# A change to a kernel

A Trainium2 kernel in Tile for eight cores. Each change is traced through the code before it is run; then its result is given, and at the end why.

## The inputs

From the reference program:

~~~python
kernel_name = 'mk_conv_preact_d2_conv_nhwc384_r4_37ca4e'
~~~

The reference program's inputs, by name, type and shape, before any split over the cores:

~~~text
x: bfloat16 [32, 56, 56, 96]
L0_conv_qkv_w: bfloat16 [288, 96]
L0_conv_qkv_b: bfloat16 [288]
L0_conv_proj_w: bfloat16 [96, 96]
L0_conv_proj_b: bfloat16 [96]
L0_conv_rel_table: bfloat16 [169, 12]
~~~

## The kernel

This version passes the check below.

~~~python
import numpy as np
import ml_dtypes
from concourse import bass, mybir
from concourse.libnrt import PhysicalAddress
from concourse.replica_groups import (
    get_dma_mask_from_physical,
    logical_to_physical_core_id,
)
BF = mybir.dt.bfloat16
F32 = mybir.dt.float32
AF = mybir.ActivationFunctionType
AL = mybir.AluOpType
ET = mybir.EngineType
NIMG = 4
TOK = 3136
SCALE = 8.0 ** -0.5
TINY = 1e-30
def input_shard_spec():
    return {"x": (("core_a", "core_b", "hbm"), None, None, None)}
def _constants():
    bf = ml_dtypes.bfloat16
    ident = np.eye(128, dtype=np.float32)
    flip = np.zeros((49, 128), np.float32)
    for kf in range(49):
        flip[kf, 48 - kf] = 1.0
        flip[kf, 64 + 48 - kf] = 1.0
    band = np.zeros((96, 2, 96), np.float32)
    for n, cnt in enumerate((1, 5)):
        for c in range(96):
            band[max(0, c - 10): min(96, c + 10), n, c] = cnt
    grp = np.zeros((96, 96), np.float32)
    for c in range(96):
        for e in range(96):
            if c // 3 == e // 3:
                grp[c, e] = 1.0
    qmask = np.zeros((96, 4), np.float32)
    for c in range(96):
        qmask[c, (c // 8) % 4] = 1.0
    perm = np.zeros((96, 4, 96), np.float32)
    for w in range(2):
        for hp in range(2):
            for h2 in range(6):
                for d in range(8):
                    perm[(2 * h2 + hp) * 8 + d, w * 2 + hp, h2 * 16 + w * 8 + d] = 1.0
    low = np.arange(7) < 4
    rowid = np.repeat(low, 7)
    colid = np.tile(low, 7)
    maskm = np.zeros((128, 4, 2, 49), np.float32)
    for kind in range(4):
        for pr in range(2):
            for w in range(2):
                m = np.ones((49, 49), bool)
                if kind >= 2:
                    m &= rowid[:, None] == rowid[None, :]
                if kind % 2 == 1 and pr == 1 and w == 1:
                    m &= colid[:, None] == colid[None, :]
                maskm[w * 64: w * 64 + 49, kind, pr, :] = m
    big = np.zeros((128, 1224), np.float32)
    big[:, 0:128] = ident
    big[0:49, 128:256] = flip
    big[0:96, 256:448] = band.reshape(96, 192)
    big[0:96, 448:832] = perm.reshape(96, 384)
    big[:, 832:1224] = maskm.reshape(128, 392)
    sml = np.zeros((128, 388), np.float32)
    sml[0:96, 0:96] = grp
    sml[0:96, 96:100] = qmask
    for m in range(3):
        for p in range(128):
            sml[p, 100 + m * 96: 196 + m * 96] = grp[(m * 128 + p) % 96]
    return big.astype(bf), sml
def kernel(tc, ins, outs):
    nc = tc.nc
    x, out = ins["x"], outs[0]
    with (
        tc.sbuf_pool(name="const", bufs=1) as cp,
        tc.sbuf_pool(name="work", bufs=2) as wp,
        tc.psum_pool(name="ps", bufs=1) as pp,
        tc.tile_pool(name="dr", bufs=1, space=bass.MemoryType.DRAM) as dr,
    ):
        land = [dr.tile([7, 56, 56, 96], BF, name=f"land{i}") for i in range(NIMG)]
        with tc.collective(
            replica_groups=[list(range(8))],
            shared_outs=[t[:] for t in land],
            sems=NIMG,
        ) as cc:
            _body(tc, nc, ins, x, out, cp, wp, pp, land, cc)
def _body(tc, nc, ins, x, out, cp, wp, pp, land, cc):
    pe, act, dve, pool = nc.tensor, nc.scalar, nc.vector, nc.gpsimd
    def psm(shape, dt, name):
        return pp.tile(shape, dt, name=name, tag="m", bufs=3)
    act.preload_act_table_set("natural_log_exp_and_others")
    def load_image(i):
        xw = wp.tile([112, 2688], BF, name="xw")
        v = xw[:].rearrange("(r h) f -> r h f", h=2)
        for r0, n, src in ((0, 53, 3), (53, 3, 0)):
            rows = x[i, src: src + n]
            nc.sync.dma_start(out=v[r0: r0 + n, 0, :], in_=rows[:, 3:31, :].rearrange("r c k -> r (c k)"))
            nc.sync.dma_start(out=v[r0: r0 + n, 1, 0:2400], in_=rows[:, 31:56, :].rearrange("r c k -> r (c k)"))
            nc.sync.dma_start(out=v[r0: r0 + n, 1, 2400:2688], in_=rows[:, 0:3, :].rearrange("r c k -> r (c k)"))
        return xw
    xws = {0: load_image(0)}
    warm = cp.tile([128, 512], BF, name="warm")
    dve.memset(warm[:], 0.0)
    def heat(n, t=None):
        if t is None:
            t = psm([128, 512], F32, "pheat")
        f = t[:]
        nd = len(f.shape)
        if nd == 3:
            f = f.rearrange("p a b -> p (a b)")
        for _ in range(n):
            pe.matmul(f, warm[:, 0: f.shape[0]], warm[:, 0: f.shape[1]], start=True, stop=True)
    heat(24)
    big_a, sml_a = _constants()
    big = cp.tile([128, 1224], BF, name="big")
    nc.scalar.dma_start(out=big[:], in_=nc.inline_tensor(big_a, name="k_big")[:, :])
    wraw = cp.tile([96, 4, 96], BF, name="wraw")
    nc.scalar.dma_start(out=wraw[:, 0:3, :], in_=ins["L0_conv_qkv_w"].rearrange("(t o) i -> o t i", t=3))
    nc.scalar.dma_start(out=wraw[:, 3, :], in_=ins["L0_conv_proj_w"][:, :])
    sml = cp.tile([128, 388], F32, name="sml")
    nc.scalar.dma_start(out=sml[:], in_=nc.inline_tensor(sml_a, name="k_sml")[:, :])
    brow = cp.tile([4, 96], BF, name="brow")
    nc.scalar.dma_start(out=brow[0:3, :], in_=ins["L0_conv_qkv_b"].rearrange("(t o) -> t o", t=3))
    nc.scalar.dma_start(out=brow[3:4, :], in_=ins["L0_conv_proj_b"].rearrange("(u o) -> u o", u=1))
    biasf = cp.tile([49, 588], BF, name="biasf")
    tab = ins["L0_conv_rel_table"]
    tap = tab[:, :]
    for ky in range(7):
        src = bass.AP(tensor=tap.tensor, offset=tap.offset + ky * 156, ap=[[12, 7], [156, 7], [1, 84]])
        (nc.sync if ky % 2 else nc.scalar).dma_start(
            out=biasf[ky * 7: ky * 7 + 7, :].rearrange("p (y f) -> p y f", y=7), in_=src)
    ident, flip, perm = big[:, 0:128], big[0:49, 128:256], big[0:96, 448:832]
    band = big[0:96, 256:448].rearrange("p (n c) -> p n c", n=2)
    maskm = big[:, 832:1224].rearrange("p (k r q) -> p k r q", k=4, r=2)
    grp, qmask = sml[0:96, 0:96], sml[0:96, 96:100]
    grp3 = sml[:, 100:388].rearrange("p (m c) -> p m c", m=3)
    ones = cp.tile([112, 1], BF, name="ones")
    dve.memset(ones[:], 1.0)
    epsc = cp.tile([96, 1], F32, name="epsc")
    dve.memset(epsc[:], 1e-5)
    tinyc = cp.tile([128, 1], F32, name="tinyc")
    dve.memset(tinyc[:], TINY)
    braw = cp.tile([96, 4], F32, name="braw")
    brb = cp.tile([96, 4], BF, name="brb")
    pbr = psm([96, 4], BF, "pbr")
    pe.transpose(pbr[:], brow[:], ident[0:4, 0:4])
    dve.tensor_copy(brb[:], pbr[:])
    dve.tensor_copy(braw[:], pbr[:])
    wt = cp.tile([96, 4, 96], BF, name="wt")
    pw = psm([96, 4, 96], BF, "pw")
    for t in range(4):
        pe.transpose(pw[:, t, :], wraw[:, t, :], ident[0:96, 0:96])
    dve.tensor_copy(wt[:], pw[:])
    wpj = cp.tile([96, 4, 96], BF, name="wpj")
    pw2 = psm([96, 4, 96], F32, "pw2")
    for t in range(4):
        pe.matmul(pw2[:, t, :], perm[:, t * 96: t * 96 + 96], wt[:, 3, :], start=True, stop=True)
    dve.tensor_copy(wpj[:], pw2[:])
    qb = cp.tile([96, 1], F32, name="qb")
    dve.tensor_scalar(qb[:], braw[:, 0:1], SCALE, None, AL.mult)
    pb = cp.tile([96, 1], F32, name="pb")
    pw3 = psm([96, 1], F32, "pw3")
    pe.matmul(pw3[:], wt[:, 3, :], brb[:, 2:3], start=True, stop=True)
    dve.tensor_tensor(pb[:], pw3[:], braw[:, 3:4], AL.add)
    eb0 = cp.tile([128, 588], BF, name="eb0")
    for lo, hi in ((0, 300), (300, 588)):
        pb_ = psm([128, 300], F32, "pbias")
        pe.matmul(pb_[:, 0: hi - lo], flip, biasf[:, lo:hi], start=True, stop=True)
        act.activation(eb0[:, lo:hi], pb_[:, 0: hi - lo], AF.Exp)
    eb = cp.tile([128, 4, 3, 2, 4, 49], BF, name="eb")
    eb0v = eb0[:].rearrange("p (q g j) -> p g j q", g=3, j=4)
    for kind in range(4):
        for pr in range(2):
            for g in range(3):
                dve.tensor_tensor(
                    eb[:, kind, g, pr, :, :],
                    eb0v[:, g],
                    maskm[:, kind, pr, :].unsqueeze(1).to_broadcast([128, 4, 49]),
                    AL.mult,
                )
    kts = [cp.tile([96, 16, 64], BF, name=f"kt{n}") for n in range(2)]
    vbs = [cp.tile([128, 8, 12, 2, 9], BF, name=f"vb{n}") for n in range(2)]
    pbuf = [cp.tile([128, 1176 + 16], BF, name=f"pb{n}") for n in range(3)]
    xn2s = [cp.tile([96, 32 * 112 + 16], BF, name=f"xn2_{n}") for n in range(1)]
    xsqs = [cp.tile([96, 32 * 112 + 16], BF, name=f"xsq_{n}") for n in range(1)]
    ssqs = [cp.tile([96, TOK + 16], BF, name=f"ssq_{n}") for n in range(1)]
    x1s = [cp.tile([96, TOK + 16], BF, name=f"x1_{n}") for n in range(2)]
    for t in kts:
        pool.memset(t[:], 0.0)
    for t in vbs:
        pool.memset(t[:], 0.0)
        pool.memset(t[0:64, :, :, 0, 8:9], 1.0)
        pool.memset(t[64:128, :, :, 1, 8:9], 1.0)
    for t in pbuf:
        pool.memset(t[:, 1176:], 1.0)
    for t in xn2s + xsqs:
        pool.memset(t[:, 32 * 112:], 0.0)
        v = t[:, 0: 32 * 112].rearrange("p (c h r) -> p c h r", h=2, r=56)
        pool.memset(v[:, 0:2, 0, :], 0.0)
        pool.memset(v[:, 30:32, 1, :], 0.0)
    a2 = cp.tile([96, 31 * 112], F32, name="a2")
    a4 = cp.tile([96, 29 * 112], F32, name="a4")
    b5 = cp.tile([96, TOK + 16], BF, name="b5")
    p2 = cp.tile([96, 31 * 112], BF, name="p2")
    for t in ssqs + x1s + [b5]:
        pool.memset(t[:, TOK:], 0.0)
    def rstd_of(mv, name):
        st = wp.tile([96, 4], F32, name=name)
        dve.tensor_copy(st[:, 0:2], mv)
        dve.tensor_tensor(st[:, 2:3], st[:, 0:1], st[:, 0:1], AL.mult)
        dve.tensor_tensor(st[:, 2:3], st[:, 1:2], st[:, 2:3], AL.subtract)
        dve.tensor_scalar(st[:, 2:3], st[:, 2:3], 0.0, None, AL.max)
        act.activation(st[:, 2:3], st[:, 2:3], AF.Ln, bias=epsc[:])
        act.activation(st[:, 2:3], st[:, 2:3], AF.Exp, scale=-0.5)
        dve.scalar_tensor_tensor(st[:, 3:4], st[:, 0:1], -1.0, st[:, 2:3], AL.mult, AL.mult)
        return st
    xts, xns, qms, st8 = {}, {}, {}, {}
    def prep(i):
        xw = xws.pop(i)
        if i + 1 < NIMG:
            xws[i + 1] = load_image(i + 1)
        x2 = wp.tile([112, 2688], BF, name="x2", bufs=1)
        if i == 0:
            dve.tensor_tensor(x2[:], xw[:], xw[:], AL.mult)
        xt = wp.tile([96, TOK], BF, name="xt")
        for e in range(4):
            pt = psm([96, 7, 112], BF, "pt")
            for f in range(7):
                j = 7 * e + f
                pe.transpose(pt[:, f, :], xw[:, j * 96: j * 96 + 96], ident[0:112, 0:112])
            src = pt[:].rearrange("p f (a b h) -> p h a b f", a=8, b=7)
            dst = xt[:].rearrange("p (a e b f) -> p e a b f", a=8, e=8, b=7)
            dve.tensor_copy(dst[:, e], src[:, 0])
            act.copy(dst[:, 4 + e], src[:, 1])
            if i > 0:
                f = slice(e * 672, e * 672 + 672)
                pool.tensor_tensor(x2[:, f], xw[:, f], xw[:, f], AL.mult)
            yield
        ps = psm([128, 2, 3], F32, "pstat")
        for k, t in ((0, xw), (1, x2)):
            for m in range(3):
                for j in range(7):
                    a = (j * 3 + m) * 128
                    pe.matmul(ps[:, k, m: m + 1], t[:, a: a + 128], ones[:], start=j == 0, stop=j == 6)
        s1 = wp.tile([128, 2, 3], F32, name="s1")
        dve.tensor_scalar(s1[:], ps[:], 1.0 / 9408.0, None, AL.mult)
        yield
        pg = psm([96, 2], F32, "pg")
        for m in range(3):
            pe.matmul(pg[:], grp3[:, m, :], s1[:, :, m], start=m == 0, stop=m == 2)
        st = rstd_of(pg[:], "st1")
        yield
        xn = wp.tile([96, TOK + 16], BF, name="xn")
        pool.memset(xn[:, TOK:], 0.0)
        dve.tensor_scalar(xn[:, 0:TOK], xt[:], st[:, 2:3], st[:, 3:4], AL.mult, AL.add)
        xts[i], xns[i] = xt, xn
        yield
    def qkv(i, ch):
        xn = xns[i]
        hq = 3 if i * 4 + ch < 5 else 1
        t0 = ch * 784
        qt = wp.tile([96, 784], BF, name="qt")
        qm = wp.tile([96, 4, 784], BF, name="qm")
        kt = kts[ch % 2]
        vb = vbs[ch % 2]
        vc = wp.tile([128, 8, 96], BF, name="vc")
        qms[i, ch] = qm
        for n in range(2):
            pq = psm([96, 392], F32, "pq")
            heat(hq, pq)
            pe.matmul(pq[:], wt[:, 0, :], xn[:, t0 + n * 392: t0 + n * 392 + 392], start=True, stop=True)
            dve.tensor_scalar(qt[:, n * 392: n * 392 + 392], pq[:], SCALE, qb[:], AL.mult, AL.add)
            yield
            pv = psm([128, 4, 96], F32, "pv")
            heat(hq, pv)
            for pr in range(4):
                for w in range(2):
                    a = t0 + ((n * 4 + pr) * 2 + w) * 49
                    pe.matmul(pv[w * 64: w * 64 + 64, pr, :], xn[:, a: a + 64], wt[:, 2, :], start=True, stop=True)
            act.copy(vc[:, n * 4: n * 4 + 4, :], pv[:])
            yield
            pk = psm([96, 392], F32, "pk")
            heat(hq, pk)
            pe.matmul(pk[:], wt[:, 1, :], xn[:, t0 + n * 392: t0 + n * 392 + 392], start=True, stop=True)
            act.copy(kt[:, n * 8: n * 8 + 8, 0:49], pk[:].rearrange("p (w q) -> p w q", w=8))
            yield
        vcv = vc[:].rearrange("p r (h d) -> p r h d", d=8)
        pool.tensor_copy(vb[0:49, :, :, 0, 0:8], vcv[0:49])
        pool.tensor_copy(vb[64:113, :, :, 1, 0:8], vcv[64:113])
        for j in range(4):
            dve.tensor_scalar(qm[:, j, :], qt[:], qmask[:, j: j + 1], None, AL.mult)
            if j == 1:
                yield
        yield
    live = {}
    def scores(s):
        i, ch, half, grpn = s // 16, s // 4 % 4, s // 2 % 2, s % 2
        kt, qm = kts[ch % 2], qms[i, ch]
        pt_ = pbuf[s % len(pbuf)]
        pt4 = pt_[:, 0:1176].rearrange("p (g r j q) -> p g r j q", g=3, r=2, j=4)
        sg = [pp.tile([128, 2, 4, 49], F32, name="sg", bufs=3) for _ in range(3)]
        for pr in range(2):
            for g in range(3):
                for w in range(2):
                    win = half * 8 + (grpn * 2 + pr) * 2 + w
                    pe.matmul(
                        sg[g][w * 64: w * 64 + 64, pr, :, :],
                        kt[32 * g: 32 * g + 32, win, :],
                        qm[32 * g: 32 * g + 32, :, win * 49: win * 49 + 49],
                        start=True, stop=True,
                    )
        for g in range(3):
            act.activation(pt4[:, g], sg[g][:], AF.Exp)
        kind = (2 if ch == 3 and half == 1 else 0) + grpn
        ebk = eb[:, kind].rearrange("p g r j q -> p (g r j q)")
        dve.tensor_tensor(pt_[:, 0:1176], pt_[:, 0:1176], ebk, AL.mult)
    def values(s):
        ch, half, grpn = s // 4 % 4, s // 2 % 2, s % 2
        vb, pt_ = vbs[ch % 2], pbuf[s % len(pbuf)]
        if grpn == 0:
            live["po"] = pp.tile([128, 4, 6, 2, 9], F32, name="po", bufs=2)
        po = live["po"]
        for pr in range(2):
            for h in range(12):
                g, j = divmod(h, 4)
                hp, h2 = h % 2, h // 2
                o = g * 392 + pr * 196 + j * 49
                pe.matmul(
                    po[hp * 64: hp * 64 + 64, grpn * 2 + pr, h2, :, :],
                    pt_[:, o: o + 64],
                    vb[:, half * 4 + grpn * 2 + pr, h, :, :],
                    start=True, stop=True,
                )
        if grpn == 1:
            rz = wp.tile([128, 4, 6, 2], F32, name="rz")
            dve.reciprocal(rz[:], po[:, :, :, :, 8])
            on = wp.tile([128, 4, 96], BF, name="on")
            dve.tensor_tensor(
                on[:].rearrange("p r (h w d) -> p (r h w) d", h=6, w=2),
                po[:].rearrange("p r h w d -> p (r h w) d")[:, :, 0:8],
                rz[:].rearrange("p r h w -> p (r h w)").unsqueeze(2).to_broadcast([128, 48, 8]),
                AL.mult,
            )
            live["on"] = on
    def turn(s):
        on = live["on"]
        ptr = psm([96, 4, 2, 64], BF, "ptr")
        for pr in range(4):
            pe.transpose(ptr[:, pr, :, :], on[:, pr, :], ident)
        ot = wp.tile([96, 2, 4, 49], BF, name="ot")
        act.copy(ot[:].rearrange("p h r q -> p r h q"), ptr[:, :, :, 0:49])
        live["ot"] = ot
    def project(s):
        i, arow = s // 16, s % 16 // 2
        xt, ot = xts[i], live["ot"]
        x1 = x1s[i % 2]
        if arow == 0:
            st8[i] = wp.tile([96, 8, 6], F32, name="bns")
        px = psm([96, 56, 7], F32, "px")
        pxv = px[:].rearrange("p (r w f) b -> p w r b f", r=4, w=2)
        xtv = xt[:].rearrange("p (a r w q) -> p a w r q", a=8, r=4, w=2)
        for w in range(2):
            for hp in range(2):
                pe.matmul(pxv[:, w], wpj[:, w * 2 + hp, :], ot[:, hp], start=hp == 0, stop=False)
            pe.matmul(pxv[:, w], ident[0:96, 0:96], xtv[:, arow, w], start=False, stop=True)
        x1v = x1[:, 0:TOK].rearrange("p (j h r) -> p j h r", h=2, r=56)
        rr = slice(arow * 7, arow * 7 + 7)
        act.activation(x1v[:, :, 1, rr], px[:, 25:53, :], AF.Identity, bias=pb[:])
        dve.tensor_scalar(x1v[:, 3:28, 0, rr], px[:, 0:25, :], pb[:], None, AL.add)
        dve.tensor_scalar(x1v[:, 0:3, 0, rr], px[:, 53:56, :], pb[:], None, AL.add)
        dve.bn_stats(st8[i][:, arow, :], px[:].rearrange("p c b -> p (c b)"))
    obs = {}
    def local(i):
        x1, stats = x1s[i % 2], st8[i]
        last = i == NIMG - 1
        mv = wp.tile([96, 4], F32, name="mv")
        dve.bn_aggr(mv[:, 0:2], stats[:])
        dve.tensor_tensor(mv[:, 0:1], mv[:, 0:1], pb[:], AL.add)
        dve.tensor_tensor(mv[:, 2:3], mv[:, 0:1], mv[:, 0:1], AL.mult)
        dve.tensor_tensor(mv[:, 1:2], mv[:, 1:2], mv[:, 2:3], AL.add)
        dve.tensor_scalar(mv[:, 2:4], mv[:, 0:2], 1.0 / 3.0, None, AL.mult)
        pg = psm([96, 2], F32, "pg")
        pe.matmul(pg[:], grp, mv[:, 2:4], start=True, stop=True)
        st = rstd_of(pg[:], "st2")
        yield
        xn2, xsq, ssq = xn2s[0], xsqs[0], ssqs[0]
        dve.tensor_scalar(xn2[:, 2 * 112: 30 * 112], x1[:, 0:TOK], st[:, 2:3], st[:, 3:4], AL.mult, AL.add)
        v = xn2[:, 0: 32 * 112].rearrange("p (c h r) -> p c h r", h=2, r=56)
        dve.tensor_copy(v[:, 30:32, 0, :], v[:, 2:4, 1, :])
        dve.tensor_copy(v[:, 0:2, 1, :], v[:, 28:30, 0, :])
        if last:
            dve.tensor_tensor(xsq[:, 0: 32 * 112], xn2[:, 0: 32 * 112], xn2[:, 0: 32 * 112], AL.mult)
            staps = [(xn2, k) for k in range(5)]
            dtaps = [(xsq, k) for k in range(5)]
        else:
            dve.tensor_tensor(p2[:], xn2[:, 0: 31 * 112], xn2[:, 112: 32 * 112], AL.add)
            staps = [(p2, 0), (p2, 2), (xn2, 4)]
            dtaps = [(b5, 0)]
        yield
        ob = wp.tile([128, 28, 96], BF, name="ob")
        obs[i] = ob
        def cols(t, lo, n):
            return t[:, lo * 112: (lo + n) * 112]
        def boxes(p):
            if not last:
                lo, n = (0, 8) if p == 0 else (4 * p + 4, 4)
                pool.tensor_tensor(cols(xsq, lo, n), cols(xn2, lo, n), cols(xn2, lo, n), AL.mult)
                lo, n = (0, 6) if p == 0 else (4 * p + 2, 4)
                pool.tensor_tensor(cols(a2, lo, n), cols(xsq, lo, n), cols(xsq, lo + 1, n), AL.add)
                lo, n = 4 * p, 4
                pool.tensor_tensor(cols(a4, lo, n), cols(a2, lo, n), cols(a2, lo + 2, n), AL.add)
                pool.tensor_tensor(cols(b5, lo, n), cols(a4, lo, n), cols(xsq, lo + 4, n), AL.add)
        def sums(p):
            ps = psm([96, 448], F32, "ps")
            for z, (t, k) in enumerate(staps):
                a = p * 448 + k * 112
                pe.matmul(ps[:], ident[0:96, 0:96], t[:, a: a + 448], start=z == 0, stop=z == len(staps) - 1)
            act.activation(ssq[:, p * 448: p * 448 + 448], ps[:], AF.Square)
            for col, cnt in ((0, 3), (1, 4), (54, 4), (55, 3)):
                o = (col % 28) * 112 + (col // 28) * 56
                if o // 448 == p:
                    dve.tensor_scalar(ssq[:, o: o + 56], ssq[:, o: o + 56], 5.0 / cnt, None, AL.mult)
        def ratio(q):
            pd = psm([128, 4, 96], F32, "pd")
            pn = psm([128, 4, 96], F32, "pn")
            pxx = psm([128, 4, 96], F32, "pxx")
            for jj in range(4):
                a = (q * 4 + jj) * 112
                for z, (t, k) in enumerate(dtaps):
                    o = a + k * 112
                    pe.matmul(pd[:, jj, :], t[:, o: o + 128], band[:, 1, :], start=z == 0, stop=z == len(dtaps) - 1)
            for jj in range(4):
                a = (q * 4 + jj) * 112
                pe.matmul(pn[:, jj, :], ssq[:, a: a + 128], band[:, 0, :], start=True, stop=True)
            for jj in range(4):
                a = (q * 4 + jj) * 112
                pe.matmul(pxx[:, jj, :], x1[:, a: a + 128], ident[0:96, 0:96], start=True, stop=True)
            ln = wp.tile([128, 384], F32, name="ln")
            act.activation(ln[:], pd[:].rearrange("p j c -> p (j c)"), AF.Ln, bias=tinyc[:])
            act.activation(ln[:], ln[:], AF.Exp, scale=-1.0)
            rt = wp.tile([128, 384], BF, name="rt")
            dve.scalar_tensor_tensor(rt[:], pn[:].rearrange("p j c -> p (j c)"), TINY, ln[:], AL.add, AL.mult)
            dve.tensor_tensor(
                ob[:, q * 4: q * 4 + 4, :].rearrange("p j c -> p (j c)"),
                pxx[:].rearrange("p j c -> p (j c)"), rt[:], AL.add,
            )
        for p in range(8):
            if p < 7:
                boxes(p)
                sums(p)
                yield
            if p > 0:
                ratio(p - 1)
                yield
    def send(i):
        ob = obs.pop(i)
        parts = []
        for hf in range(2):
            for r0, n, dst in ((0, 53, 3), (53, 3, 0)):
                p0 = hf * 56 + r0
                parts.append((ob[p0: p0 + n, :, :].rearrange("p j c -> p (j c)"), dst, n, hf))
        for arm in tc.SwitchCoreId([ET.Pool, ET.SP]):
            rank = arm.logical % 8
            base = arm.logical - rank
            me = arm.pa.phys
            if rank == 0:
                inc = 0
                for r in range(1, 8):
                    other = logical_to_physical_core_id(base + r, arm.node_id_4)
                    inc += 4 * bin(get_dma_mask_from_physical(other, me)).count("1")
                cc.wait_entry_barrier(synchronizes=[land[i][:]])
                cc.wait_inc(cc.sems[i], inc, acquire=[land[i][:]])
                for src, dst, n, hf in parts:
                    nc.sync.dma_start(
                        out=out[i, dst: dst + n, hf * 28: hf * 28 + 28, :].rearrange("r c k -> r (c k)"), in_=src)
                ov = out.rearrange("(r i) h w c -> r i (h w c)", i=NIMG)
                nc.sync.dma_start(
                    out=ov[1:8, i, :].rearrange("r (p f) -> p r f", p=128),
                    in_=land[i][:].rearrange("r h w c -> r (h w c)").rearrange("r (p f) -> p r f", p=128),
                )
            else:
                dstc = logical_to_physical_core_id(base, arm.node_id_4)
                pa = PhysicalAddress.from_phys(dstc, node_id=arm.node_id_4)
                for src, dst, n, hf in parts:
                    cc.remote_dma(
                        land[i][rank - 1, dst: dst + n, hf * 28: hf * 28 + 28, :].rearrange("r c k -> r (c k)"),
                        src,
                        remote_sem=cc.sems[i],
                        pid=pa.pnc,
                        routing_id=pa.rid,
                        dma_engine_mask=get_dma_mask_from_physical(me, dstc),
                    )
    def run(gen, n=1 << 30):
        for _ in range(n):
            if next(gen, StopIteration) is StopIteration:
                return
    run(prep(0))
    run(qkv(0, 0))
    nslot = 16 * NIMG
    pend = loc = None
    with tc.manual_schedule(engines={ET.PE, ET.Activation, ET.DVE, ET.Pool}):
        for s in range(nslot + 4):
            i, t = s // 16, s % 16
            if s < nslot:
                scores(s)
            if 1 <= s <= nslot:
                values(s - 1)
            if s >= 2 and s % 2 == 0 and s - 2 < nslot:
                turn(s - 2)
            if s >= 3 and s % 2 == 1 and s - 3 < nslot:
                project(s - 3)
            if s >= nslot:
                continue
            if t == 0:
                pend = prep(i + 1) if i + 1 < NIMG else iter(())
            if t % 4 == 0 and t < 12:
                nq = s // 4 + 1
                nxt = qkv(nq // 4, nq % 4)
            if t == 12:
                run(pend)
                nxt = qkv(i + 1, 0) if i + 1 < NIMG else iter(())
            run(nxt, 2)
            if t >= 2:
                run(pend, 1)
            if t == 3 and i >= 1:
                loc = local(i - 1)
            if loc is not None and t >= 3:
                run(loc, 2 if t >= 9 else 1)
            if t == 15 and i >= 1:
                run(loc)
            if t == 1 and i >= 2:
                send(i - 2)
        loc = local(NIMG - 1)
        run(loc, 2)
        send(NIMG - 2)
        run(loc)
    send(NIMG - 1)
~~~

## The check

Each version is built for the chip and then run in the instruction-level simulator with its race detector on. The run must end, and the outputs must be finite and agree with the reference within bounds. A version can fail by a data race, a semaphore race, a deadlock, NaN or inf, wrong values, a read of memory that it has not written, or a refusal by the build. The simulator fills memory that was never written with NaN and refuses most reads of bytes that still belong to an earlier tile. Tile gives a tile its slot at its first write; tiles of one tag take their slots in the order in which the code first writes them, while other ready work may be reordered; a deadlock over slots is found when the kernel is built.

## Change 1, to the kernel above

~~~diff
--- before.py
+++ after.py
@@ -180,7 +180,7 @@
                 )
     kts = [cp.tile([96, 16, 64], BF, name=f"kt{n}") for n in range(2)]
     vbs = [cp.tile([128, 8, 12, 2, 9], BF, name=f"vb{n}") for n in range(2)]
-    pbuf = [cp.tile([128, 1176 + 16], BF, name=f"pb{n}") for n in range(3)]
+    pbuf = [cp.tile([128, 1176 + 16], BF, name=f"pb{n}") for n in range(4)]
     xn2s = [cp.tile([96, 32 * 112 + 16], BF, name=f"xn2_{n}") for n in range(1)]
     xsqs = [cp.tile([96, 32 * 112 + 16], BF, name=f"xsq_{n}") for n in range(1)]
     ssqs = [cp.tile([96, TOK + 16], BF, name=f"ssq_{n}") for n in range(1)]
@@ -257,7 +257,7 @@
         yield
     def qkv(i, ch):
         xn = xns[i]
-        hq = 3 if i * 4 + ch < 5 else 1
+        hq = 1 if i * 4 + ch < 5 else 0
         t0 = ch * 784
         qt = wp.tile([96, 784], BF, name="qt")
         qm = wp.tile([96, 4, 784], BF, name="qm")
@@ -311,6 +311,9 @@
                     )
         for g in range(3):
             act.activation(pt4[:, g], sg[g][:], AF.Exp)
+    def weigh(s):
+        ch, half, grpn = s // 4 % 4, s // 2 % 2, s % 2
+        pt_ = pbuf[s % len(pbuf)]
         kind = (2 if ch == 3 and half == 1 else 0) + grpn
         ebk = eb[:, kind].rearrange("p g r j q -> p (g r j q)")
         dve.tensor_tensor(pt_[:, 0:1176], pt_[:, 0:1176], ebk, AL.mult)
@@ -499,16 +502,18 @@
     nslot = 16 * NIMG
     pend = loc = None
     with tc.manual_schedule(engines={ET.PE, ET.Activation, ET.DVE, ET.Pool}):
-        for s in range(nslot + 4):
+        for s in range(nslot + 6):
             i, t = s // 16, s % 16
+            if 1 <= s <= nslot:
+                weigh(s - 1)
             if s < nslot:
                 scores(s)
-            if 1 <= s <= nslot:
-                values(s - 1)
-            if s >= 2 and s % 2 == 0 and s - 2 < nslot:
-                turn(s - 2)
-            if s >= 3 and s % 2 == 1 and s - 3 < nslot:
-                project(s - 3)
+            if 2 <= s <= nslot + 1:
+                values(s - 2)
+            if s >= 4 and s % 2 == 0 and s - 4 < nslot:
+                turn(s - 4)
+            if s >= 5 and s % 2 == 1 and s - 5 < nslot:
+                project(s - 5)
             if s >= nslot:
                 continue
             if t == 0:
@@ -520,16 +525,16 @@
                 run(pend)
                 nxt = qkv(i + 1, 0) if i + 1 < NIMG else iter(())
             run(nxt, 2)
-            if t >= 2:
+            if t >= 5:
                 run(pend, 1)
-            if t == 3 and i >= 1:
+            if t == 6 and i >= 1:
                 loc = local(i - 1)
-            if loc is not None and t >= 3:
-                run(loc, 2 if t >= 9 else 1)
-            if t == 15 and i >= 1:
+            if loc is not None:
+                run(loc, 2 if 6 <= t < 9 else 1)
+            if t == 4 and i >= 2:
                 run(loc)
-            if t == 1 and i >= 2:
                 send(i - 2)
+        run(loc)
         loc = local(NIMG - 1)
         run(loc, 2)
         send(NIMG - 2)
~~~

### Trace

1. Hunks in order.
 - `pbuf`: 3 to 4 const tiles of [128, 1192] BF, one more 2384 B per partition. Its length feeds `s % len(pbuf)`.
 - `hq`: 3/1 becomes 1/0, so warm-up matmuls into `pq`, `pv`, `pk` (tag `m`) shrink or vanish.
 - `weigh(s)`: the `ebk` multiply is split out of `scores`. It touches `pbuf` and `eb` on DVE.
 - Main loop: range `nslot + 6`; `weigh(s - 1)` first, then `scores(s)`, `values(s - 2)`, `turn(s - 4)`, `project(s - 5)`.
 - `prep` steps start at t=5, `local` at t=6 with a new pace, its flush and `send` at t=4. One `run(loc)` is added after the loop.

2. Space. Const tiles sum to about 113.5 KB with four `pbuf` (9536 B). Work tiles sum to about 79.6 KB: `xw` 10752, `x2` 5376, `xt` 12544, `xn` 12608, `qm` 12544, `ob` 10752, the rest about 15 KB. The total is near 193,000 B. The Trainium skill's SBUF page gives about 208 KiB usable, or 212,992 B. Nearly 20 KB remain.

3. Does removing `heat` expose unwritten PSUM? From `i * 4 + ch` of 5 on, `heat(0, pq)` only evaluates `f.shape`. `pq` and `pk` are then first written by matmuls covering all [96, 392]. `pv` gets `pv[w * 64: w * 64 + 64, pr, :]` for 4 `pr` and 2 `w`, so 128 partitions by 384 columns. The `xn[:, a: a + 64]` operand reaches 3087+64=3151 of 3152, with the tail memset. Each matmul has `start=True`, which overwrites whatever the bits were. Nothing unwritten is read.

4. `pbuf` rotation. At s=0 only `scores(0)` writes buffer 0. At s=1 `weigh(0)` multiplies buffer 0 and `scores(1)` writes buffer 1. At s=2: `weigh(1)` on 1, `scores(2)` on 2, `values(0)` on 0. At s=4 `scores(4)` rewrites buffer 0, whose `values(0)` was issued at s=2. Slot 63 is in buffer 3: exp at s=63, `weigh(63)` at s=64 by `1 <= s <= nslot`, `values(63)` at s=65 by `2 <= s <= nslot + 1`. Columns 1176: of all four are set by `for t in pbuf: pool.memset(t[:, 1176:], 1.0)`. All names used inside `weigh` (`ch`, `half`, `grpn`, `pt_`) are defined there, and `i` is not needed. The engine crossings ACT to DVE to PE are tile dependencies in program order.

5. Do `vbs` and `kts`, only two each, survive the later `values`? While slots 4k..4k+3 run, `qkv` for chunk k+1 advances two steps a slot. Its sixth yield falls at 4k+2, so the `vb` copy is issued at 4k+3. That buffer last served chunk k-1, whose slot 4k-1 has `values` at s=4k+1. For k=1: `values(3)` at s=5, rewrite at s=7. `kt` is rewritten from the third step, s=4k+1, while chunk k-1's last `scores` was at 4k-1. `qm` (two slots) is first written at 4k+3. Each reuse comes after the last reader.

6. The `live` hand-offs. `values` sets `on` at odd s for slot s-2. At even s, `turn(s - 4)` needs the pair (s-4, s-3), whose `on` was set by `values(s-3)` at s-1. The `values(s - 2)` just before it has `grpn == 0` and only replaces `po`. At odd s, `project(s - 5)` uses `ot` from `turn(s-5)` at s-1. First trip: `on` at s=3, `turn(0)` at s=4, `project(0)` at s=5. Last: `values(63)` at 65, `turn(62)` at 66, `project(62)` at 67. The loop runs to 69, and 68 and 69 are idle by `s - 4 < nslot` and `s - 5 < nslot`.

7. Would `xt`, with two slots, block? The last `project` of image i-1 is `project(16i-2)`, at s=16i+3, t=3. `prep(i+1)` writes the tile reusing that slot from its first step at t=5. The earlier t=2 would have placed the DVE write ahead of the reader; `if t >= 5:` avoids the cycle. Steps t=5..11 are seven, matching its seven yields (four tiles, `s1`, `st`, `xn`). `run(pend)` at t=12 finishes before `qkv(i + 1, 0)` reads `xns`.

8. `x1s`, `bns` and `local`. `local(i-1)` starts at t=6 of image i; the last `bn_stats` of i-1 is at t=3. Its steps: two a slot at t=6,7,8 and one at t=9..15, so 13 of 16 yields. Three more come at t=0..2 of image i+1, it ends at t=3, and `run(loc)` at t=4 is empty. The first write to the same `x1s` by image i+1 is `project` arow 0 at t=5, after the last `pxx` matmul. `bns` of image i takes its slot at t=5 while i-1's is still live, two in two slots. `xn2s[0]`, `ssqs[0]`, `b5` pass to the next `local` at t=6, after the previous one ended.

9. `send`. At i=2, t=4 `send(0)` pops `obs[0]`, set during image 1; at i=3, t=4 `send(1)` follows the end of `local(1)`. `local(2)` has 13 steps done when slots end; the new `run(loc)` completes it after `project(62)`, before `loc = local(NIMG - 1)` replaces the name. Then `send(2)`, and `send(3)` after the last flush. Each `cc.sems[i]` and `land[i]` is still used once, so wait counts are unchanged. `ob` of image 2 is written in image 3 from t=7 on, after `send(0)` was issued in image 2.

10. PSUM slots. `m` 3, `sg` 3, `po` 2 make eight banks. Every generator step consumes its `m` tiles before yielding, `ratio` holding the most, three. `scores(s)` waits on exps of s-1, earlier in ACT's order. PE's `values(s-2)` waits on `weigh(s-2)`, issued a slot before. `po` opens at even s and is drained at the next odd s. No instruction waits on a later one of its own queue.

11. Weighing. No fault was found. The riskiest new access is `project`'s write of `x1s` and the `xt` reuse around the image boundary. These are closed by `if t == 4 and i >= 2: run(loc)` ahead of t=5 and by `if t >= 5: run(pend, 1)`. The forecast is a pass, with small doubt left for effects of the schedule not visible in the lines.

Verdict before the run: it passes the check (chance of passing: 90 in 100).

### Result

The version passed the check.

## Why change 1 passed

A near version deadlocked:

~~~text
concourse.bass_interp.DeadlockException: Deadlock detected!
Tile xt_3071 (needed by I-3080, InstTensorCopy from kernel.py::233) is waiting for a slot of tag 'xt' (without tag= or offset=, a tile's tag is its name) of pool 'work' (bufs=2); all of that tag's slots are held by xt_1714, xt_557.
Tile pxx_3085 (needed by I-3094, InstMatmult from kernel.py::440) is waiting for a slot of tag 'm' of pool 'ps' (bufs=3); all of that tag's slots are held by pd_3083, pn_3084, pt_3072.
If the tiles on a line above must be live at the same time, raise bufs= for their tag or give some of them another tag.
[cut]
~~~

From that version to this one:

~~~diff
--- before.py
+++ after.py
@@ -526,5 +526,5 @@
                 nxt = qkv(i + 1, 0) if i + 1 < NIMG else iter(())
             run(nxt, 2)
-            if t >= 2:
+            if t >= 5:
                 run(pend, 1)
             if t == 6 and i >= 1:
~~~

The easiest place to break was the two-slot `xt` at the image boundary. With `project(s - 5)`, image i-1's last reader of its `xt` is `project(16i-2)` at t=3 of image i. `prep(i + 1)` needs that slot, and `if t >= 5:` puts its first write after the reader in program order.

The near version differs only in `if t >= 2:`. Its message shows `xt_3071` waiting on `xt_1714` and `xt_557`, and `pxx_3085` waiting on `pd_3083`, `pn_3084` and `pt_3072`. `xt_3071` and `pt_3072` are numbered together, so this is a first `prep` step, which the near version takes at t=2; only at i=2 does a step of `local` follow one, so this is i=2, t=2. The `prep` step puts transposes into `pt` and a DVE copy waiting for `xt`. The step of `local(0)` that follows is `ratio(6)`, whose `pxx` is the fourth `m` tile wanted. PE stops there, so `project(30)` at s=35, which would free image 1's `xt`, is never reached; DVE sits at the copy, ahead of the read that would free `pn`, and ACT at its own copy into that `xt`, ahead of the read that would free `pd`.

The rule, from the message and from Tile's release of a tile, which depends on all its accesses, is that a slot returns only after its last reader. A reader queued behind an instruction that needs the blocked writer closes a cycle, unless another of that tag's slots can come free. Starting at t=5 also puts `prep` after `ratio(6)` at t=2, so their `m` tiles do not meet. The pass settles nothing about a chip.

The trace in hindsight. The forecast was right. Step 7 decided it: it named the t=2 start and the `xt` cycle that the near version's message confirms. It did not name the `m` half: `pxx_3085` behind `pt_3072`, which stops PE before `project`. That half is needed: at i=1, t=2 the near version also queues the write of `prep(2)` ahead of `project(14)`, but no `local` runs there, PE reaches the reader, and the slot was granted, since `xt_1714` holds it in the message.

Step 11 credits `if t == 4 and i >= 2: run(loc)` with closing the `x1s` reuse. By step 8's own count that call is empty; the pace of `local`, which ends at t=3, closes it.

Step 9 is false where it says "`ob` of image 2 is written in image 3 from t=7 on". At t=6 `local(2)` takes steps 1 and 2, at t=7 steps 3 and 4; `ratio(0)`, the first writer of `ob`, is step 5, at t=8. The conclusion stands, since `send(0)` was issued in image 2.

The other counts hold on recount: seven `prep` yields, sixteen `local` yields, and about 193,000 B. The result settles the doubt left in step 11 for the simulator.

To carry over. When a pipeline stage is delayed, recount the slot of the last reader of each double-buffered tile, and check that the next writer starts after it in program order, together with the PSUM tiles the writer's step holds meanwhile.
